# Edge-convolution max aggregation with residual layer norm: projection table, gathered running max over sorted edges, cross-partition carry repair, and normalisation, on hand-placed semaphores

A Trainium2 kernel in raw Bass, reviewed for correctness before it was run.

## The reference

~~~python
import numpy as np
import jax
import jax.numpy as jnp
def _softmax(x, axis=-1):
    return jax.nn.softmax(x, axis=axis)
def _gelu(x):
    return jax.nn.gelu(x, approximate=True)
def _silu(x):
    return jax.nn.silu(x)
def _sigmoid(x):
    return jax.nn.sigmoid(x)
def _layernorm(x, axis=-1, eps=1e-05):
    m = jnp.mean(x, axis=axis, keepdims=True)
    v = jnp.var(x, axis=axis, keepdims=True)
    return (x - m) / jnp.sqrt(v + eps)
def _scatter_add(tgt, idx, src, axis=0):
    return tgt.at[idx].add(src)
def _segment_sum(src, seg, n):
    return jax.ops.segment_sum(src, seg, n)
kernel_name = 'mk_gnn_resnorm_d1_gnn_r8_04a72b'
def setup_inputs(seed: int=0):
    np.random.seed(seed)
    _w = jnp.asarray
    def _rec_inputs():
        import jax
        import jax.numpy as jnp
        _gk = jax.random.key(seed)
        x = -0.0008691 + 1 * jax.random.normal(jax.random.fold_in(_gk, 1), (6250, 128), jnp.float32)
        _s = jax.random.randint(jax.random.fold_in(_gk, 2), (100000,), 0, 6250, jnp.int32)
        _d = jax.random.randint(jax.random.fold_in(_gk, 3), (100000,), 0, 6250, jnp.int32)
        _loop = jnp.arange(6250, dtype=jnp.int32)
        src = jnp.concatenate([_s, _d, _loop])
        dst = jnp.concatenate([_d, _s, _loop])
        _o = jnp.argsort(dst, stable=True)
        src = src[_o]
        dst = dst[_o]
        return (x, src, dst)
    x, src, dst = _rec_inputs()
    def _L0_gnn_setup():
        import jax, jax.numpy as jnp
        import numpy as np
        N_NODES = 1250
        N_EDGES = 80000
        IN_CH = 128
        OUT_CH = 128
        key = jax.random.key(seed)
        k1, k2, k3, k4 = jax.random.split(key, 4)
        x = jax.random.normal(k1, (N_NODES, IN_CH), dtype=jnp.float32)
        edge_index = jax.random.randint(k2, (2, N_EDGES), 0, N_NODES, dtype=jnp.int64)
        bound = 1.0 / np.sqrt(2 * IN_CH)
        W = jax.random.uniform(k3, (OUT_CH, 2 * IN_CH), dtype=jnp.float32, minval=-bound, maxval=bound)
        b = jax.random.uniform(k4, (OUT_CH,), dtype=jnp.float32, minval=-bound, maxval=bound)
        return {'x': x, 'W': W, 'b': b, 'edge_index': edge_index}
    _L0_gnn_all = _L0_gnn_setup()
    _L0_gnn_in = {k: v for k, v in _L0_gnn_all.items() if k in ('W', 'b')}
    del _L0_gnn_all
    return {'x': x, 'src': src, 'dst': dst, 'L0_gnn_W': _L0_gnn_in['W'], 'L0_gnn_b': _L0_gnn_in['b']}
def reference(x, src, dst, L0_gnn_W, L0_gnn_b):
    import jax
    import jax.numpy as jnp
    def _L0_gnn_ref(x, W, b, edge_index):
        import jax, jax.numpy as jnp
        import numpy as np
        N_NODES = 1250
        N_EDGES = 80000
        IN_CH = 128
        OUT_CH = 128
        src, dst = (edge_index[0], edge_index[1])
        x_i = x[dst]
        x_j = x[src]
        feat = jnp.concatenate([x_i, x_j - x_i], axis=-1)
        msg = feat @ W.T + b
        out = jax.ops.segment_max(msg, dst, num_segments=x.shape[0])
        return jnp.where(jnp.isfinite(out), out, 0.0)
    edge_index = jnp.stack([src, dst])
    x = _layernorm(x + _L0_gnn_ref(x, L0_gnn_W, L0_gnn_b, edge_index), axis=-1)
    return x
_drawn_inputs = setup_inputs
def setup_inputs(seed=0):
    import zlib
    import numpy as np
    out = dict(_drawn_inputs(seed))
    spreads = {}
    factors = {}
    for name, (base, spread) in spreads.items():
        noise = np.random.default_rng([zlib.crc32(name.encode()), seed]).standard_normal(out[name].shape)
        drawn = base * np.exp(spread * noise) if base else spread * noise
        out[name] = jnp.asarray(drawn.astype(out[name].dtype))
    for name, factor in factors.items():
        out[name] = (out[name] * factor).astype(out[name].dtype)
    return out
~~~

## The kernel

A first version; none has passed the check yet.

The kernel splits the message into a per-destination term, x @ (W1-W2).T + b, and a per-source term, x @ W2.T. The source term goes into a DRAM table. Sorted edges are laid 1612 per partition, their source rows are gathered, and a segmented running max is folded column by column and written to a history in DRAM. One-hot matmuls count edges per node to find each segment's last edge. A transposed scan carries maxima across partition boundaries, and the final rows are gathered, added to the destination term and x, and layer-normalised.

~~~python
from contextlib import ExitStack
import concourse.bass as bass
from concourse import mybir
P = 128
F32 = mybir.dt.float32
BF16 = mybir.dt.bfloat16
I32 = mybir.dt.int32
ALU = mybir.AluOpType
ACT = mybir.ActivationFunctionType
AX_X = mybir.AxisListType.X
F32_MAX = 3.4028234663852886e38
ROUND = 12582912.0
FAR = float(1 << 20)
EPS = 1e-5
def largest_divisor(n, most):
    return max(d for d in range(1, most + 1) if n % d == 0)
def build(nc, x, src, dst, W, b, out):
    N, D = x.shape
    E, = src.shape
    HI = largest_divisor(N, P - 1)
    LO = N // HI
    EDGE_COLS = -(-E // P)
    LAST_COLS = E - (P - 1) * EDGE_COLS
    U = largest_divisor(EDGE_COLS // 2, 16)
    BLOCKS = EDGE_COLS // U
    PAIRS = BLOCKS // 2
    assert PAIRS * 2 * U == EDGE_COLS and 0 < LAST_COLS <= EDGE_COLS and D == P
    HISTORY_ROWS = P * EDGE_COLS
    GROUP = 4
    GROUPS = -(-LO // GROUP)
    CHUNK_GROUPS = [0, 2, 5, 8, 11, GROUPS]
    CHUNKS = len(CHUNK_GROUPS) - 1
    CHUNK_LO = [min(g * GROUP, LO) for g in CHUNK_GROUPS]
    OUT_LO = [0, 10, 20, 30, 38, 44, 48, LO]
    OUTS = len(OUT_LO) - 1
    OUT_W = max(OUT_LO[i + 1] - OUT_LO[i] for i in range(OUTS))
    HI_SPLIT = [(0, HI // 16 * 16), (HI // 16 * 16, HI)]
    EDGE_SPLIT = [(0, 112), (112, P - 1)]
    table = nc.dram_tensor("table", [N, D], F32, kind="Internal").ap()
    history = nc.dram_tensor("history", [HISTORY_ROWS + P, D], F32, kind="Internal").ap()
    history_cols = history[0:HISTORY_ROWS, :].rearrange("(p k) d -> p (k d)", p=P)
    x_rows = x.rearrange("(h l) d -> h (l d)", l=LO)
    table_rows = table.rearrange("(h l) d -> h (l d)", l=LO)
    out_rows = out.rearrange("(h l) d -> h (l d)", l=LO)
    with ExitStack() as ctx:
        def sb(name, shape, dt=F32):
            return ctx.enter_context(nc.sbuf_tensor(name, shape, dt))
        def ps(name, shape):
            return ctx.enter_context(nc.psum_tensor(name, shape, F32))
        def sem(name):
            return ctx.enter_context(nc.semaphore(name))
        x_sb = sb("x_sb", [P, LO, D])
        xT = sb("xT", [P, LO, HI])
        A = sb("A", [P, LO, D])
        M = sb("M", [P, LO, D])
        finite = sb("finite", [P, 2, OUT_W, D], I32)
        w_sb = sb("w_sb", [P, 2 * D])
        w_diff = sb("w_diff", [P, D])
        w2T = sb("w2T", [P, D])
        wdT = sb("wdT", [P, D])
        b_bc = sb("b_bc", [P, D])
        ident = sb("ident", [P, P])
        before = sb("before", [P, P])
        digit_i = sb("digit_i", [P, P], I32)
        digit = sb("digit", [P, P], BF16)
        zeros = sb("zeros", [P, P], BF16)
        eps = sb("eps", [P, 1])
        src_sb = sb("src_sb", [P, EDGE_COLS], I32)
        dst_i = sb("dst_i", [P, EDGE_COLS + 2], I32)
        dst_f = sb("dst_f", [P, EDGE_COLS + 2])
        change = sb("change", [P, EDGE_COLS + 1])
        col_i = sb("col_i", [P, EDGE_COLS], I32)
        work = sb("work", [P, EDGE_COLS])
        hi_bf = sb("hi_bf", [P, EDGE_COLS], BF16)
        lo_bf = sb("lo_bf", [P, EDGE_COLS], BF16)
        stage = [sb(f"stage{i}", [P, U], I32) for i in range(2)]
        rows = [sb(f"rows{i}", [P, U, D]) for i in range(2)]
        running = [sb(f"running{i}", [P, U, D]) for i in range(2)]
        hot_hi = [sb(f"hot_hi{i}", [P, U, HI], BF16) for i in range(2)]
        hot_lo = [sb(f"hot_lo{i}", [P, U, LO], BF16) for i in range(2)]
        count = sb("count", [P, LO])
        upto = sb("upto", [P, LO])
        rowsum = sb("rowsum", [P, 1])
        offset = sb("offset", [P, 1])
        end_idx = sb("end_idx", [P, LO], I32)
        nonempty = sb("nonempty", [P, LO])
        ones_lo = sb("ones_lo", [P, LO])
        flags = sb("flags", [P, 2])
        caps = sb("caps", [P, 2])
        full_bc = sb("full_bc", [P, P])
        full_capT = sb("full_capT", [P, P])
        first_end = sb("first_end", [P, 1])
        has_end = sb("has_end", [P, 1])
        base_i = sb("base_i", [P, 2], I32)
        base_f = sb("base_f", [P, 2])
        fix_from = sb("fix_from", [P, 1])
        fix_to = sb("fix_to", [P, 1])
        fix_from_i = sb("fix_from_i", [P, 1], I32)
        fix_to_i = sb("fix_to_i", [P, 1], I32)
        fix_rows = sb("fix_rows", [P, D])
        fixed = sb("fixed", [P, D])
        carryT = sb("carryT", [P, P + 1])
        stats = sb("stats", [P, LO, 6])
        mean_var = sb("mean_var", [P, LO, 2])
        std = sb("std", [P, LO])
        rstd = sb("rstd", [P, LO])
        shift = sb("shift", [P, LO])
        p_xT = [ps(f"p_xT{i}", [P, 512]) for i in range(2)]
        p_B = [ps(f"p_B{i}", [P, 512]) for i in range(2)]
        p_w = ps("p_w", [P, 512])
        p_count = ps("p_count", [P, 512])
        p_small = ps("p_small", [P, 512])
        p_carry = ps("p_carry", [P, 512])
        s_const = sem("s_const")
        s_x = [sem(f"s_x{c}") for c in range(CHUNKS)]
        s_w = sem("s_w")
        s_edges_clear = sem("s_edges_clear")
        s_edges = sem("s_edges")
        s_wdiff = sem("s_wdiff")
        s_pw = sem("s_pw")
        s_wT = sem("s_wT")
        s_pxT = sem("s_pxT")
        s_xT = sem("s_xT")
        s_pB = sem("s_pB")
        s_B = sem("s_B")
        s_pA = sem("s_pA")
        s_A = sem("s_A")
        s_table = sem("s_table")
        s_dve = sem("s_dve")
        s_fullbc = sem("s_fullbc")
        s_pfull = sem("s_pfull")
        s_staged = sem("s_staged")
        s_go = sem("s_go")
        s_rows = [sem(f"s_rows{i}") for i in range(2)]
        s_steps = sem("s_steps")
        s_hot = sem("s_hot")
        s_counted = sem("s_counted")
        s_history = [sem(f"s_history{i}") for i in range(2)]
        s_rowsum = sem("s_rowsum")
        s_poffset = sem("s_poffset")
        s_ends = sem("s_ends")
        s_fix_read = sem("s_fix_read")
        s_pT = sem("s_pT")
        s_carryT = sem("s_carryT")
        s_pcarry = sem("s_pcarry")
        s_fixed = sem("s_fixed")
        s_fix_written = sem("s_fix_written")
        s_max = [sem(f"s_max{c}") for c in range(OUTS)]
        s_var = sem("s_var")
        s_std = sem("s_std")
        s_shift = sem("s_shift")
        s_normed = sem("s_normed")
        s_out = sem("s_out")
        block = ctx.enter_context(nc.Block())
        LAST = (BLOCKS - 1) % 2
        def group_lo(g):
            return g * GROUP, min((g + 1) * GROUP, LO)
        def chunk_of(g):
            return max(c for c in range(CHUNKS) if CHUNK_GROUPS[c] <= g)
        @block.sync
        def _(sp):
            sp.dma_start(w_sb[:, :], W).then_inc(s_w, 16)
            sp.dma_start(b_bc[:, :], b.rearrange("(a d) -> a d", a=1).to_broadcast([P, D])).then_inc(s_w, 16)
            for c in range(CHUNKS):
                for h0, h1 in HI_SPLIT:
                    sp.dma_start(x_sb[h0:h1, CHUNK_LO[c]:CHUNK_LO[c + 1], :],
                                 x_rows[h0:h1, CHUNK_LO[c] * D:CHUNK_LO[c + 1] * D]).then_inc(s_x[c], 16)
            sp.wait_ge(s_edges_clear, 3)
            src_main = src[0:(P - 1) * EDGE_COLS].rearrange("(p k) -> p k", k=EDGE_COLS)
            for p0, p1 in EDGE_SPLIT:
                sp.dma_start(src_sb[p0:p1, :], src_main[p0:p1, :]).then_inc(s_edges, 16)
            sp.dma_start(src_sb[P - 1:P, 0:LAST_COLS],
                         src[(P - 1) * EDGE_COLS:E].rearrange("(a k) -> a k", a=1)).then_inc(s_edges, 16)
            dst_main = dst[0:(P - 1) * EDGE_COLS].rearrange("(p k) -> p k", k=EDGE_COLS)
            dst_next = dst[EDGE_COLS:EDGE_COLS * P - EDGE_COLS].rearrange("(p k) -> p k", k=EDGE_COLS)
            for p0, p1 in EDGE_SPLIT:
                sp.dma_start(dst_i[p0:p1, 1:EDGE_COLS + 1], dst_main[p0:p1, :]).then_inc(s_edges, 16)
            sp.dma_start(dst_i[P - 1:P, 1:LAST_COLS + 1],
                         dst[(P - 1) * EDGE_COLS:E].rearrange("(a k) -> a k", a=1)).then_inc(s_edges, 16)
            sp.dma_start(dst_i[1:P, 0:1], dst_main[0:P - 1, EDGE_COLS - 1:EDGE_COLS],
                         allow_slow_non_contiguous=True).then_inc(s_edges, 16)
            sp.dma_start(dst_i[0:P - 2, EDGE_COLS + 1:EDGE_COLS + 2], dst_next[:, 0:1],
                         allow_slow_non_contiguous=True).then_inc(s_edges, 16)
            sp.dma_start(dst_i[P - 2:P - 1, EDGE_COLS + 1:EDGE_COLS + 2],
                         dst[(P - 1) * EDGE_COLS:(P - 1) * EDGE_COLS + 1].rearrange("(a k) -> a k", a=1)
                         ).then_inc(s_edges, 16)
            for c in range(CHUNKS):
                sp.wait_ge(s_B, CHUNK_GROUPS[c + 1])
                for h0, h1 in HI_SPLIT:
                    sp.dma_start(table_rows[h0:h1, CHUNK_LO[c] * D:CHUNK_LO[c + 1] * D],
                                 M[h0:h1, CHUNK_LO[c]:CHUNK_LO[c + 1], :]).then_inc(s_table, 16)
            def write_history(j, par):
                sp.wait_ge(s_steps, (j + 1) * U)
                sp.dma_start(history_cols[:, bass.ds(j * (U * D), U * D)],
                             running[par][:, :, :].rearrange("p u d -> p (u d)")).then_inc(s_history[par], 16)
            with sp.Fori(0, PAIRS) as i:
                for par in range(2):
                    write_history(i * 2 + par, par)
            for c in range(OUTS):
                l0, l1 = OUT_LO[c], OUT_LO[c + 1]
                sp.wait_ge(s_normed, l1)
                for h0, h1 in HI_SPLIT:
                    sp.dma_start(out_rows[h0:h1, l0 * D:l1 * D], M[h0:h1, l0:l1, :]).then_inc(s_out, 16)
            sp.wait_ge(s_out, 16 * len(HI_SPLIT) * OUTS)
        @block.gpsimd
        def _(pool):
            pool.memset(ident[:, :], 0.0).then_inc(s_const, 1)
            pool.memset(before[:, :], 0.0).then_inc(s_const, 1)
            pool.memset(src_sb[:, LAST_COLS:EDGE_COLS], 0).then_inc(s_edges_clear, 1)
            pool.memset(dst_i[:, LAST_COLS + 1:EDGE_COLS + 2], N).then_inc(s_edges_clear, 1)
            pool.memset(dst_i[:, 0:1], -1).then_inc(s_edges_clear, 1)
            pool.wait_ge(s_const, 2)
            pool.affine_select(out=ident[:, :], in_=ident[:, :], compare_op=ALU.not_equal, fill=1.0,
                               base=0, pattern=[[-1, P]], channel_multiplier=1).then_inc(s_const, 1)
            pool.affine_select(out=before[:, :], in_=before[:, :], compare_op=ALU.is_ge, fill=1.0,
                               base=0, pattern=[[-1, P]], channel_multiplier=1).then_inc(s_const, 1)
            pool.iota(digit_i[:, :], pattern=[[1, P]], base=0, channel_multiplier=0).then_inc(s_const, 1)
            pool.iota(col_i[:, :], pattern=[[1, EDGE_COLS]], base=0, channel_multiplier=0).then_inc(s_const, 1)
            pool.iota(base_i[:, 0:1], pattern=[[0, 1]], base=0, channel_multiplier=EDGE_COLS).then_inc(s_const, 1)
            pool.iota(base_i[:, 1:2], pattern=[[0, 1]], base=HISTORY_ROWS, channel_multiplier=1
                      ).then_inc(s_const, 1)
            pool.wait_ge(s_table, 16 * len(HI_SPLIT) * CHUNKS)
            def gather_rows(j, par, first):
                pool.wait_ge(s_staged, j + 1)
                if not first:
                    pool.wait_ge(s_steps, (j - 1) * U)
                pool.sem_inc(s_go, 1)
                for u in range(U):
                    pool.indirect_dma_start(
                        out=rows[par][:, u, :], out_offset=None, in_=table[:, :],
                        in_offset=bass.IndirectOffsetOnAxis(ap=stage[par][:, u:u + 1], axis=0),
                    ).then_inc(s_rows[par], 16)
            for par in range(2):
                gather_rows(par, par, True)
            with pool.Fori(1, PAIRS) as i:
                for par in range(2):
                    gather_rows(i * 2 + par, par, False)
            for par in range(2):
                pool.wait_ge(s_history[par], 16 * PAIRS)
            pool.wait_ge(s_ends, 1)
            pool.indirect_dma_start(
                out=fix_rows[:, :], out_offset=None, in_=history[:, :],
                in_offset=bass.IndirectOffsetOnAxis(ap=fix_from_i[:, 0:1], axis=0)).then_inc(s_fix_read, 16)
            pool.wait_ge(s_fixed, 1)
            pool.indirect_dma_start(
                out=history[:, :], out_offset=bass.IndirectOffsetOnAxis(ap=fix_to_i[:, 0:1], axis=0),
                in_=fixed[:, :], in_offset=None).then_inc(s_fix_written, 16)
            pool.wait_ge(s_fix_written, 16)
            for c in range(OUTS):
                for l in range(OUT_LO[c], OUT_LO[c + 1]):
                    pool.indirect_dma_start(
                        out=M[:, l, :], out_offset=None, in_=history[:, :],
                        in_offset=bass.IndirectOffsetOnAxis(ap=end_idx[:, l:l + 1], axis=0),
                    ).then_inc(s_max[c], 16)
        @block.scalar
        def _(act):
            for g in range(GROUPS):
                l0, l1 = group_lo(g)
                act.wait_ge(s_pB, g + 1)
                act.copy(M[0:HI, l0:l1, :].rearrange("p l d -> p (l d)"),
                         p_B[g % 2][0:HI, 0:(l1 - l0) * D]).then_inc(s_B, 1)
            def stage_block(j, i, par, first):
                if not first:
                    act.wait_ge(s_rows[par], i * (16 * U))
                act.copy(stage[par][:, :], src_sb[:, bass.ds(j * U, U)]).then_inc(s_staged, 1)
            act.wait_ge(s_edges, 16 * 9)
            for par in range(2):
                stage_block(par, 0, par, True)
            with act.Fori(1, PAIRS) as i:
                for par in range(2):
                    stage_block(i * 2 + par, i, par, False)
            for c in range(OUTS):
                l0, l1 = OUT_LO[c], OUT_LO[c + 1]
                act.wait_ge(s_var, c + 1)
                act.activation(std[0:HI, l0:l1], mean_var[0:HI, l0:l1, 1], ACT.Sqrt,
                               bias=eps[0:HI, 0:1]).then_inc(s_std, 1)
                act.wait_ge(s_shift, c + 1)
                for l in range(l0, l1):
                    act.activation(M[0:HI, l, :], x_sb[0:HI, l, :], ACT.Identity,
                                   scale=rstd[0:HI, l:l + 1], bias=shift[0:HI, l:l + 1]).then_inc(s_normed, 1)
        @block.tensor
        def _(pe):
            pe.wait_ge(s_const, 4)
            pe.wait_ge(s_wdiff, 1)
            pe.transpose(p_w[:, 0:D], w_sb[:, D:2 * D], ident[:, :]).then_inc(s_pw, 1)
            pe.transpose(p_w[:, D:2 * D], w_diff[:, :], ident[:, :]).then_inc(s_pw, 1)
            def transpose_x(g):
                l0, l1 = group_lo(g)
                for h in range(len(HI_SPLIT)):
                    pe.wait_ge(s_x[chunk_of(g)], 16 * len(HI_SPLIT))
                if g >= 2:
                    pe.wait_ge(s_xT, g - 1)
                for l in range(l0, l1):
                    mm = pe.transpose(p_xT[g % 2][:, (l - l0) * HI:(l - l0 + 1) * HI],
                                      x_sb[0:HI, l, :], ident[0:HI, 0:HI])
                mm.then_inc(s_pxT, 1)
            def project_B(g):
                l0, l1 = group_lo(g)
                pe.wait_ge(s_xT, g + 1)
                if g == 0:
                    pe.wait_ge(s_wT, 2)
                if g >= 2:
                    pe.wait_ge(s_B, g - 1)
                for l in range(l0, l1):
                    mm = pe.matmul(p_B[g % 2][0:HI, (l - l0) * D:(l - l0 + 1) * D], xT[:, l, :], w2T[:, :],
                                   start=True, stop=True)
                mm.then_inc(s_pB, 1)
            def project_A(g):
                l0, l1 = group_lo(g)
                if g < 2:
                    pe.wait_ge(s_B, GROUPS)
                else:
                    pe.wait_ge(s_A, g - 1)
                for l in range(l0, l1):
                    mm = pe.matmul(p_B[g % 2][0:HI, (l - l0) * D:(l - l0 + 1) * D], xT[:, l, :], wdT[:, :],
                                   start=True, stop=True)
                mm.then_inc(s_pA, 1)
            transpose_x(0)
            for g in range(GROUPS):
                if g + 1 < GROUPS:
                    transpose_x(g + 1)
                project_B(g)
            for g in range(GROUPS):
                project_A(g)
            pe.wait_ge(s_fullbc, 1)
            pe.transpose(p_small[:, 0:P], full_bc[:, :], ident[:, :]).then_inc(s_pfull, 1)
            pe.matmul(p_count[0:HI, 0:LO], zeros[:, 0:HI], zeros[:, 0:LO], start=True, stop=False,
                      skip_group_check=True)
            def count_block(j, par):
                pe.wait_ge(s_hot, (j + 1) * 2)
                for u in range(U):
                    mm = pe.matmul(p_count[0:HI, 0:LO], hot_hi[par][:, u, :], hot_lo[par][:, u, :],
                                   start=False, stop=False, skip_group_check=True)
                mm.then_inc(s_counted, 1)
            with pe.Fori(0, PAIRS) as i:
                for par in range(2):
                    count_block(i * 2 + par, par)
            pe.wait_ge(s_rowsum, 1)
            pe.matmul(p_small[0:HI, P:P + 1], before[0:HI, 0:HI], rowsum[0:HI, 0:1],
                      start=True, stop=True).then_inc(s_poffset, 1)
            pe.wait_ge(s_steps, EDGE_COLS)
            pe.transpose(p_carry[:, 0:P], running[LAST][:, U - 1, :], ident[:, :]).then_inc(s_pT, 1)
            pe.wait_ge(s_carryT, 1)
            pe.transpose(p_carry[:, P:2 * P], carryT[:, 0:P], ident[:, :]).then_inc(s_pcarry, 1)
        @block.vector
        def _(dve):
            done = [0]
            def chain(ins):
                done[0] += 1
                ins.then_inc(s_dve, 1)
                dve.wait_ge(s_dve, done[0])
            dve.memset(zeros[:, :], 0.0)
            dve.memset(eps[:, :], EPS)
            dve.memset(ones_lo[:, :], 1.0)
            dve.memset(end_idx[:, :], 0)
            dve.memset(carryT[:, 0:1], 0.0)
            chain(dve.memset(running[1][:, U - 1, :], 0.0))
            dve.wait_ge(s_w, 32)
            dve.tensor_tensor(w_diff[:, :], w_sb[:, 0:D], w_sb[:, D:2 * D], ALU.subtract).then_inc(s_wdiff, 1)
            dve.wait_ge(s_pw, 2)
            dve.tensor_copy(w2T[:, :], p_w[:, 0:D]).then_inc(s_wT, 1)
            dve.tensor_copy(wdT[:, :], p_w[:, D:2 * D]).then_inc(s_wT, 1)
            for g in range(GROUPS):
                l0, l1 = group_lo(g)
                dve.wait_ge(s_pxT, g + 1)
                dve.tensor_copy(xT[:, l0:l1, :].rearrange("p l h -> p (l h)"),
                                p_xT[g % 2][:, 0:(l1 - l0) * HI]).then_inc(s_xT, 1)
            dve.wait_ge(s_edges, 16 * 9)
            chain(dve.tensor_copy(dst_f[:, :], dst_i[:, :]))
            chain(dve.tensor_tensor(change[:, :], dst_f[:, 1:EDGE_COLS + 2], dst_f[:, 0:EDGE_COLS + 1],
                                    ALU.not_equal))
            dve.tensor_reduce(flags[:, 1:2], change[:, 0:EDGE_COLS], AX_X, ALU.max)
            dve.wait_ge(s_const, 8)
            chain(dve.tensor_copy(work[:, :], col_i[:, :]))
            chain(dve.scalar_tensor_tensor(out=work[:, :], in0=change[:, 1:EDGE_COLS + 1], scalar=-FAR,
                                           in1=work[:, :], op0=ALU.mult, op1=ALU.add))
            dve.tensor_reduce(first_end[:, :], work[:, :], AX_X, ALU.min)
            chain(dve.tensor_copy(flags[:, 0:1], change[:, 0:1]))
            chain(dve.memset(change[:, 0:1], 1.0))
            for t in (change, flags):
                o = caps if t is flags else change
                chain(dve.tensor_scalar(o[:, :], t[:, :], -2.0, 1.0, ALU.mult, ALU.add))
                chain(dve.tensor_scalar(o[:, :], o[:, :], F32_MAX, None, ALU.mult))
            dve.tensor_copy(full_bc[:, :], caps[:, 1:2].to_broadcast([P, P])).then_inc(s_fullbc, 1)
            chain(dve.tensor_copy(base_f[:, :], base_i[:, :]))
            chain(dve.tensor_scalar(has_end[:, :], first_end[:, :], 0.0, None, ALU.is_lt))
            chain(dve.scalar_tensor_tensor(out=first_end[:, :], in0=has_end[:, :], scalar=FAR,
                                           in1=first_end[:, :], op0=ALU.mult, op1=ALU.add))
            chain(dve.tensor_tensor(fix_from[:, :], first_end[:, :], base_f[:, 0:1], ALU.add))
            chain(dve.tensor_tensor(fix_to[:, :], fix_from[:, :], base_f[:, 1:2], ALU.subtract))
            chain(dve.scalar_tensor_tensor(out=fix_to[:, :], in0=fix_to[:, :], scalar=has_end[:, 0:1],
                                           in1=base_f[:, 1:2], op0=ALU.mult, op1=ALU.add))
            dve.tensor_copy(fix_from_i[:, :], fix_from[:, :])
            dve.tensor_copy(fix_to_i[:, :], fix_to[:, :])
            dst_own = dst_f[:, 1:EDGE_COLS + 1]
            dve.tensor_copy(digit[:, :], digit_i[:, :])
            chain(dve.tensor_scalar(work[:, :], dst_own, (LO - 1) / 2.0, 1.0 / LO, ALU.subtract, ALU.mult))
            chain(dve.tensor_scalar(work[:, :], work[:, :], ROUND, None, ALU.add))
            chain(dve.tensor_scalar(work[:, :], work[:, :], ROUND, None, ALU.subtract))
            dve.tensor_copy(hi_bf[:, :], work[:, :])
            chain(dve.scalar_tensor_tensor(out=lo_bf[:, :], in0=work[:, :], scalar=-float(LO), in1=dst_own,
                                           op0=ALU.mult, op1=ALU.add))
            for g in range(GROUPS):
                l0, l1 = group_lo(g)
                dve.wait_ge(s_pA, g + 1)
                dve.tensor_tensor(A[0:HI, l0:l1, :],
                                  p_B[g % 2][0:HI, 0:(l1 - l0) * D].rearrange("p (l d) -> p l d", d=D),
                                  b_bc[0:HI, :].unsqueeze(1).to_broadcast([HI, l1 - l0, D]),
                                  ALU.add).then_inc(s_A, 1)
            dve.wait_ge(s_pfull, 1)
            chain(dve.tensor_copy(full_capT[:, :], p_small[:, 0:P]))
            def one_hots(j, par, first):
                if not first:
                    dve.wait_ge(s_counted, j - 1)
                for hot, dig, width in ((hot_hi, hi_bf, HI), (hot_lo, lo_bf, LO)):
                    dve.tensor_tensor(hot[par][:, :, :],
                                      dig[:, bass.ds(j * U, U)].unsqueeze(2).to_broadcast([P, U, width]),
                                      digit[:, 0:width].unsqueeze(1).to_broadcast([P, U, width]),
                                      ALU.is_equal).then_inc(s_hot, 1)
            def fold(j, i, par, first):
                dve.wait_ge(s_rows[par], (i + 1) * (16 * U))
                if not first:
                    dve.wait_ge(s_history[par], i * 16)
                for u in range(U):
                    before_row = running[par][:, u - 1, :] if u else running[1 - par][:, U - 1, :]
                    if not (first and par == 0 and u == 0):
                        dve.wait_ge(s_steps, j * U + u)
                    dve.scalar_tensor_tensor(out=running[par][:, u, :], in0=before_row,
                                             scalar=change[:, bass.ds(j * U + u, 1)],
                                             in1=rows[par][:, u, :], op0=ALU.min, op1=ALU.max
                                             ).then_inc(s_steps, 1)
            for par in range(2):
                one_hots(par, par, True)
                fold(par, 0, par, True)
            with dve.Fori(1, PAIRS - 1) as i:
                for par in range(2):
                    one_hots(i * 2 + par, par, False)
                    fold(i * 2 + par, i, par, False)
            for par in range(2):
                one_hots(BLOCKS - 2 + par, par, False)
            fold(BLOCKS - 2, PAIRS - 1, 0, False)
            dve.wait_ge(s_counted, BLOCKS)
            chain(dve.tensor_copy(count[0:HI, :], p_count[0:HI, 0:LO]))
            chain(dve.tensor_tensor_scan(upto[0:HI, :], ones_lo[0:HI, :], count[0:HI, :], 0.0,
                                         ALU.mult, ALU.add))
            dve.tensor_copy(rowsum[0:HI, :], upto[0:HI, LO - 1:LO]).then_inc(s_rowsum, 1)
            dve.wait_ge(s_poffset, 1)
            chain(dve.tensor_copy(offset[0:HI, :], p_small[0:HI, P:P + 1]))
            chain(dve.tensor_scalar(upto[0:HI, :], upto[0:HI, :], offset[0:HI, 0:1], -1.0, ALU.add, ALU.add))
            chain(dve.tensor_scalar(end_idx[0:HI, :], upto[0:HI, :], 0.0, None, ALU.max))
            chain(dve.tensor_scalar(nonempty[0:HI, :], count[0:HI, :], 0.0, None, ALU.is_gt))
            chain(dve.tensor_scalar(nonempty[0:HI, :], nonempty[0:HI, :], 2.0, -1.0, ALU.mult, ALU.add))
            chain(dve.tensor_scalar(nonempty[0:HI, :], nonempty[0:HI, :], F32_MAX, None, ALU.mult))
            dve.tensor_tensor(A[0:HI, :, :], A[0:HI, :, :],
                              nonempty[0:HI, :].unsqueeze(2).to_broadcast([HI, LO, D]),
                              ALU.min).then_inc(s_ends, 1)
            fold(BLOCKS - 1, PAIRS - 1, 1, False)
            dve.wait_ge(s_pT, 1)
            dve.tensor_tensor_scan(carryT[:, 1:P + 1], full_capT[:, :], p_carry[:, 0:P], 0.0,
                                   ALU.min, ALU.max).then_inc(s_carryT, 1)
            dve.wait_ge(s_pcarry, 1)
            dve.wait_ge(s_fix_read, 16)
            dve.scalar_tensor_tensor(out=fixed[:, :], in0=p_carry[:, P:2 * P], scalar=caps[:, 0:1],
                                     in1=fix_rows[:, :], op0=ALU.min, op1=ALU.max).then_inc(s_fixed, 1)
            for c in range(OUTS):
                l0, l1 = OUT_LO[c], OUT_LO[c + 1]
                m, xs = M[0:HI, l0:l1, :], x_sb[0:HI, l0:l1, :]
                ok = finite[0:HI, c % 2, 0:l1 - l0, :]
                dve.wait_ge(s_max[c], 16 * (l1 - l0))
                chain(dve.tensor_tensor(m, m, A[0:HI, l0:l1, :], ALU.add))
                chain(dve.tensor_scalar(ok, m, -F32_MAX, None, ALU.is_gt))
                chain(dve.scalar_tensor_tensor(out=ok, in0=m, scalar=F32_MAX, in1=ok,
                                               op0=ALU.is_lt, op1=ALU.mult))
                chain(dve.tensor_tensor(m, m, xs, ALU.add))
                chain(dve.copy_predicated(xs, ok, m))
                for l in range(l0, l1):
                    s = dve.bn_stats(stats[0:HI, l, :], x_sb[0:HI, l, :])
                chain(s)
                for l in range(l0, l1):
                    s = dve.bn_aggr(mean_var[0:HI, l, :], stats[0:HI, l, :])
                s.then_inc(s_var, 1)
                dve.wait_ge(s_std, c + 1)
                chain(dve.reciprocal(rstd[0:HI, l0:l1], std[0:HI, l0:l1]))
                dve.scalar_tensor_tensor(out=shift[0:HI, l0:l1], in0=mean_var[0:HI, l0:l1, 0], scalar=-1.0,
                                         in1=rstd[0:HI, l0:l1], op0=ALU.mult, op1=ALU.mult).then_inc(s_shift, 1)
_INS = ['x', 'src', 'dst', 'L0_gnn_W', 'L0_gnn_b']
_OUTS = [((6250, 128), 'float32')]
def kernel(**inputs):
    import numpy as np
    import concourse.bacc as bacc
    from concourse.bass_utils import run_bass_kernel_spmd
    nc = bacc.Bacc("TRN2", target_bir_lowering=False, num_devices=1)
    arrays, args = {}, []
    for name in _INS:
        a = np.ascontiguousarray(inputs[name])
        arrays[f"in_{name}_dram"] = a
        args.append(nc.dram_tensor(f"in_{name}_dram", a.shape, mybir.dt.from_np(a.dtype), kind="ExternalInput").ap())
    for i, (shape, dtype) in enumerate(_OUTS):
        args.append(nc.dram_tensor(f"out_{i}_dram", shape, mybir.dt.from_np(np.dtype(dtype)), kind="ExternalOutput").ap())
    build(nc, *args)
    r = run_bass_kernel_spmd(nc, [arrays], core_ids=[0])
    return r.results[0]["out_0_dram"]
~~~

## The check

The check is the build for the chip, then a run in the instruction-level simulator with its race detector on. The run must end, and the outputs must be finite and agree with the reference within bounds. The ways it can end:

A. it passes
B. a data race: two accesses to the same memory (SBUF, PSUM or DRAM) that nothing orders, a PSUM bank conflict among them
C. a semaphore race: a wait that different increments can meet, or an increment or clear that is not ordered with a wait and can change what the wait sees
D. deadlock or hang: instructions wait on each other for ever, whether the build finds the cycle, the simulator stops, or the run times out
E. NaN or inf turns up in an output or on the way
F. wrong values: finite, but they differ from the reference by more than the check allows
G. a read of memory that was never written or still holds another tile's data, or an access out of bounds
H. the build refuses the kernel: no space, an operand or instruction that the hardware rules do not allow, or a check of the builder such as low-precision accumulation
I. the chip stops the program with an error

## The review, before the run

**Sizes.** HI=125, LO=50, EDGE_COLS=1612, LAST_COLS=1526, U=13, BLOCKS=124, PAIRS=62, GROUPS=13. SBUF adds up to about 204,000 bytes per partition, under the roughly 208 KiB the Trainium skill's SBUF page leaves usable. Eight PSUM tensors of 2 KiB fill the eight banks exactly.

**Gather loop.**
- `rows[par]` is overwritten only after `pool.wait_ge(s_steps, (j - 1) * U)`, which means fold j-2 has finished.
- `stage[par]` is rewritten after `act.wait_ge(s_rows[par], i * (16 * U))`, so all 13 earlier index reads are done.
- Thirteen DMAs share `s_rows[par]`, and waits use whole blocks of 208. The next block on that parity needs `s_staged` and `s_steps`, so its increments cannot satisfy an earlier wait.
- `s_go` is incremented and never waited on, which is harmless.

**Fold and history.**
- Each step waits on its predecessor with `dve.wait_ge(s_steps, j * U + u)`. The one skipped wait reads `running[1]`, whose memset is chained.
- `running[par]` is reused after `s_history[par] >= i * 16`, with one write in flight per parity. Totals are 62*16=992, as the pool expects.
- Adjacent history blocks may be in flight together, but they write disjoint column ranges of DRAM.

**Counting.**
- `hot[par]` is reused after `s_counted >= j - 1`, and PE waits for `(j + 1) * 2` on `s_hot`.
- A zero matmul with `start=True` opens `p_count`, and the rest accumulate. No other matmul writes that bank, so the clearing rule on the Trainium skill's PSUM page does no damage here.
- Both one-hot blocks 122 and 123 are issued before `dve.wait_ge(s_counted, BLOCKS)`, so there is no cycle.

**PSUM reuse.**
- `p_xT` and `p_B` alternate behind `s_xT`, `s_B` and `s_A`. `project_A` waits for all 13 ACT copies first.
- The second writes to `p_small` and `p_carry` wait on `s_rowsum` and `s_carryT`, after DVE has read the first contents.

**M.** It holds the B table, then the gathered maxima, then the output. `s_table` reaches 16*2*5=160 before any gather overwrites M. `s_max[c]` counts whole chunks. DVE's last read of M precedes `s_var`, ACT's write follows `s_shift`, and SP waits for `s_normed >= l1`.

**Uninitialised data and bounds.** `s_edges` counts nine DMAs against `16 * 9`. Pads are memset before the DMAs, behind `s_edges_clear >= 3`. Partition 0's previous value is -1, and partition 126's next value has its own DMA. `end_idx` is zeroed, so partitions 125-127 gather row 0. Dummy history rows are written but never read.

**Same-engine hazards on DVE.** Unchained writes such as `flags[:, 1:2]`, `digit`, `hi_bf` and `fix_to_i` are followed by a chained instruction or a cross-engine round trip before use. `A` after the `nonempty` min is ordered through `s_ends`, the pool DMA and `s_fix_read`.

**Numerics.**
- The digit split rounds h + (l-24.5)/50, within ±0.49 of h, so the result is exact. Digits up to 125 fit bf16.
- Row numbers up to 206,463 are below 2^24.
- Caps are ±F32_MAX, finite, and reach PE only through a transpose.
- Padding digit 125 matches no column in 0..124.
- The carry scan resets on any start in a row. `caps[:, 0]` blocks the carry when column 0 starts a segment.
- Unique `fix_to` rows avoid duplicate scatter targets.

**Least trusted place.** Builder acceptance is the weakest point.
- `scalar=change[:, bass.ds(j * U + u, 1)]` puts a register-held address in a scalar operand.
- Several DMAs pair `[h, l, d]` with `[h, (l d)]`, for example `x_sb[h0:h1, ...]` with `x_rows[...]`, and rely on equal element counts.
- `p_count` is read while its last matmul still has `stop=False`, relying on `skip_group_check=True`.
- The int32 predicate and ACT int32 copy also need acceptance.

None of these is contradicted by a known rule. No ordering gap was found.

Chances: A 60%, B 8%, C 4%, D 4%, E 3%, F 6%, G 2%, H 12%, I 1%.

Forecast: A

## The result

The version passed the check.

## Why

The kernel built and passed one simulator run with the race detector on. No variant with a part left out is shown, so each counterfactual below is not run and rests on reading the code.

**Gather, fold and history.** Each of the two `rows` buffers is filled 62 times.
- The pool refills `rows[par]` for block j only after `pool.wait_ge(s_steps, (j - 1) * U)`, which means folds 0 to j-2 have finished. A threshold one block lower would let a gather land under a fold that is still reading.
- A fold waits for `(i + 1) * (16 * U)` on `s_rows[par]`, 208 per block. The next gather of that parity cannot start before this fold ends, so only the full set of 13 DMAs can meet the wait.
- `dve.wait_ge(s_history[par], i * 16)` keeps `running[par]` from being overwritten while its earlier write is in flight. One write fewer in that count would be a race.

**Same-engine chain.** Each fold step after the first reads the row that the previous step wrote, after `dve.wait_ge(s_steps, j * U + u)`. The Trainium skill's page "VectorE: DVE Perf Modes" says program order does not make such a read safe.

**Carry repair through DRAM.** The repair gather waits for both parities, `16 * PAIRS` = 992 each. The scatter is followed by `pool.wait_ge(s_fix_written, 16)` before the final gathers. That wait is needed although one queue issues both: the skill's page "DMA: Bandwidth & Descriptors" says a shared queue does not order a read after a write.

**Restart at each partition.** `change[:, 0:1]` is set to 1.0 and becomes a cap of -F32_MAX, so column 0 discards its predecessor. Without that memset, a row that continues a segment would fold in the 0.0 seed of `running[1]` and raise negative maxima. The real column-0 flag is copied to `flags[:, 0:1]` first, so the repair still knows whether to admit the carry.

**Counts and digits.** The subtraction of `(LO - 1) / 2.0` leaves the quotient within 0.49 of the high digit. Without it, low digits above 25 would round up to the wrong one. Padding node 6250 gives digit 125, outside columns 0 to 124. One zero matmul with `start=True` opens `p_count`; `start=True` in the counting loop would discard earlier counts.

**Finite caps.** ±F32_MAX stays finite through a transpose. An infinite cap would itself be an inf on the way.

**Build.** The register-held scalar address, the int32 predicate and the paired DMA shapes were all accepted, and the simulator run accepted the read of an accumulation group never marked `stop=True`.

**Not settled.** Every node has a self loop, so `nonempty` is always true and the empty-node path never selects a row. Nodes average 33 edges against 1612 per partition, so a partition without a segment end, with its dummy scatter row and whole-row carry, is not plausibly exercised either. The run does not show which waits are redundant.

## On a chip

The pass leaves open whether ScalarE's `Sqrt` is as close on silicon as in the simulator: the skill's page "ScalarE: Activation LUTs" gives it a loose table budget and advises measuring it. Nothing shown gives a run time, or a chip run of the register-held scalar operand.

## The review in hindsight

The forecast was right. The deciding step was matching the main shared buffers with a wait and a real count: 208 per gather block, 992 history increments per parity, 160 for `s_table`, 144 for `s_edges`. It also went past the threshold to ask whether later increments could meet an earlier wait, and answered with the gates on the next block: "The next block on that parity needs `s_staged` and `s_steps`".

Naming builder acceptance as the weakest point, at 12%, was sensible. Those constructs cannot be proved legal by tracing order, and the run settled them as accepted.

One statement needs a condition: "Dummy history rows are written but never read". They are written only for a partition with no segment end, and these inputs are not expected to produce one. The review also gave little on why the repair is correct. It did not say that only the first segment end of a partition needs repair, nor that self loops leave the empty-node path idle. Neither gap affects the forecast.

## What to carry to other kernels

When several DMAs share a semaphore, check that the wait asks for the full sum and that no later DMA's increments can help to meet it. When a DMA reads DRAM that another DMA wrote, look for a completion wait between them, even on one queue. For a running reduction split over partitions, check what the first column of each row folds in and what reopens the boundary afterwards. Then ask which branches the given inputs never reach, because a pass does not test the values those would give.
